# A change to a kernel

A Trainium2 kernel in raw Bass. Each change is traced through the code before it is run; then its result is given, and at the end why.

## The inputs

From the reference program:

~~~python
kernel_name = 'mk_xattn_ffn_d1_seqx_r4_57e658'
~~~

The reference program's inputs, by name, type and shape:

~~~text
x: float32 [4, 512, 256]
ctx_1024: float32 [4, 1601, 256]
L0_xattn_Wq: float32 [256, 256]
L0_xattn_bq: float32 [256]
L0_xattn_Wk: float32 [256, 256]
L0_xattn_bk: float32 [256]
L0_xattn_Wv: float32 [256, 256]
L0_xattn_bv: float32 [256]
L0_xattn_Wo: float32 [256, 256]
L0_xattn_bo: float32 [256]
L0_ffn_gate_w: float32 [8, 256]
L0_ffn_w_up: float32 [8, 768, 256]
L0_ffn_w_down: float32 [8, 256, 384]
L0_ffn_sg_gate: float32 [384, 256]
L0_ffn_sg_up: float32 [384, 256]
L0_ffn_sg_down: float32 [256, 384]
~~~

## The kernel

This version passes the check below. Parts that the changes do not touch are left out, as marked.

~~~python
from contextlib import ExitStack
import concourse.bass as bass
from concourse import mybir
P = 128
F32 = mybir.dt.float32
F32R = mybir.dt.float32r
BF16 = mybir.dt.bfloat16
I32 = mybir.dt.int32
ALU = mybir.AluOpType
ACT = mybir.ActivationFunctionType
AX = mybir.AxisListType
NUM_HEADS = 16
# ... lines 13 to 15 left out
DMA = 16
def build(nc, x, ctxT, wqT, bq, wkT, bk, wvT, bv, woT, bo, gwT, wupT, wdnT, sgT, suT, sdT, out):
    B, S, D = x.shape
    H = NUM_HEADS
    DK = D // H
# ... lines 21 to 23 left out
    C = D // P
    QT = S // P
    N = B * S
    T = N // P
    E = gwT.shape[1]
    HALF = sgT.shape[1]
    M = HALF // P
    TOP_K = 2
    NT = (TOP_K * N + E * (P - 1)) // P
    NT += 1 - NT % 2
    N_SHARED_1 = B - 1
    Z = NT // (4 * (B - 1) + 1)
    assert NT == Z * (4 * (B - 1) + 1) and M == B - 1
    SCALE = float(DK) ** -0.5
    Q_PART = (0, 0, 1, 1, 0, 2)
    K_PART = (0, 1, 0, 1, 2, 0)
    ROWS = DK * len(Q_PART)
    assert S == 512 and D == 256 and H == 2 * HH and ROWS == 96
    with ExitStack() as ctx:
        def sb(name, shape, dt=F32):
# ... lines 44 to 51 stand in the diff
        xs_all = sb("x_res", [P, T, D])
        wdn = sb("w_down", [P, M, E * D])
        wsg = sb("w_sg", [P, C, HALF])
        wsu = sb("w_su", [P, C, HALF])
        wsd = sb("w_sd", [P, M, D])
        gw = sb("gate_w", [P, C, E])
        ident = sb("ident", [P, P])
        identb = sb("identb", [P, P], BF16)
        maskb = sb("maskb", [P, P], BF16)
        beforeb = sb("beforeb", [P, P], BF16)
        onesb = sb("onesb", [P, P], BF16)
# ... lines 63 to 68 stand in the diff
        st_c = sb("st_c", [P, T])
        mean = sb("mean", [P, T])
        rstd = sb("rstd", [P, T])
        std = sb("std", [P, T])
        credit = sb("credit", [P, 4])
        KB = 256
# ... lines 75 to 81 stand in the diff
        ROUTER = 10 * KB
        with nc.sbuf_tensor("router", [P, ROUTER], F32) as router:
            pass
        wup_hi = sb("wup_hi", [P, C, E * 2 * HALF], F32R)
        with nc.sbuf_tensor("wup", [P, C, E * 2 * HALF], F32) as wup:
            pass
        wup_lo = sb("wup_lo", [P, C, E * 2 * HALF], F32R)
        region, size, used = [attention], [REGION], [0]
        def part(words):
            lo = used[0]
            used[0] += words
            assert used[0] <= size[0], used[0] / KB
            return region[0][:, lo:lo + words]
        def parts_of(tensor, words):
            region[0], size[0], used[0] = tensor, words, 0
        xnT = part(C * N).rearrange("p (c n) -> p c n", c=C)
        cT = part(C * N).rearrange("p (c n) -> p c n", c=C)
        pT_at = [sum(HG * (S - P * j) for j in range(k)) for k in range(QT + 1)]
        pT_all = part(pT_at[QT])
        pT = [pT_all[:, pT_at[k]:pT_at[k + 1]].rearrange("p (h q) -> p h q", h=HG) for k in range(QT)]
        qstack = part(2 * HH * S // 2).bitcast(BF16).rearrange("p (a h n) -> p a h n", a=2, h=HH)
        kstack = part(2 * HH * S // 2).bitcast(BF16).rearrange("p (a h n) -> p a h n", a=2, h=HH)
        val = part(2 * S).rearrange("p (a n) -> p a n", a=2)
        rem = part(2 * S).rearrange("p (a n) -> p a n", a=2)
        parts = part(2 * 3 * S // 2).bitcast(BF16).rearrange("p (a i n) -> p a i n", a=2, i=3)
        mneg = part(QT * HG).rearrange("p (k h) -> p k h", k=QT)
        mrem = part(QT * HG).rearrange("p (k h) -> p k h", k=QT)
        mparts = part(QT * 3 * HG // 2).bitcast(BF16).rearrange("p (k i h) -> p k i h", k=QT, i=3)
        mrows = part(S // 2).bitcast(BF16)
        vaug = part(QT * H * 32).rearrange("p (k h w) -> p k h w", k=QT, h=H)
        oT = part(NG * S).rearrange("p (g n) -> p g n", g=NG)
        attn = part(QT * D).rearrange("p (k d) -> p k d", k=QT)
        attnT = part(C * S).rearrange("p (c n) -> p c n", c=C)
        cV = part(C * S).rearrange("p (c n) -> p c n", c=C)
        wq = part(C * D).rearrange("p (c n) -> p c n", c=C)
        wk = part(C * D).rearrange("p (c n) -> p c n", c=C)
        wv = part(C * D).rearrange("p (c n) -> p c n", c=C)
        wo = part(C * D).rearrange("p (c n) -> p c n", c=C)
        bv_bc = part(D)
        bo_bc = part(D)
# ... lines 122 to 131 stand in the diff
        TE = T * E
        parts_of(moe, C * N)
        e_x = part(2 * D).rearrange("p (a d) -> p a d", a=2)
        e_sg = part(2 * HALF).rearrange("p (a d) -> p a d", a=2)
        e_h = part(2 * HALF).rearrange("p (a d) -> p a d", a=2)
# ... lines 137 to 145 stand in the diff
        lg, io, io8, oh1, oh2, ra, rb, rslot = (te() for _ in range(8))
        selb = part(TE // 2).bitcast(BF16).rearrange("p (t e) -> p t e", e=E)
        m1, m2, i1, i2, dl, ex, sm = (part(T) for _ in range(7))
        k128 = part(E * T).rearrange("p (e k) -> p e k", e=E)
        upto = part(E * E).rearrange("p (a b) -> p a b", a=E)
        tot, tiles_of, ends, base = (part(E) for _ in range(4))
        ee = part(E * E).rearrange("p (a b) -> p a b", a=E)
        tio = part(NT * E).rearrange("p (t e) -> p t e", e=E)
        tcmp = part(NT * E).rearrange("p (t e) -> p t e", e=E)
        tnum = part(NT)
        slotf = part(TOP_K * T).rearrange("p (k t) -> p k t", k=TOP_K)
        ld_x = [sem(f"ld_x{b}") for b in range(B)]
# ... lines 158 to 164 stand in the diff
            ("val_ready", "part1_ready", "rem_ready", "part2_ready", "parts_ready"))
        rows_in = [sem("rows_in0"), sem("rows_in1")]
        max_ready, mpart_step, mparts_ready, max_in = (sem(n) for n in
            ("max_ready", "mpart_step", "mparts_ready", "max_in"))
        bo_added = sem("bo_added")
        pv_full, pv_free = sem("pv_full"), sem("pv_free")
        a_full, a_free, b_full, b_free = sem("a_full"), sem("a_free"), sem("b_full"), sem("b_free")
        p_masked, rc_ready, mask_turn = sem("p_masked"), sem("rc_ready"), sem("mask_turn")
        lt_full, lt_read, lg_read, logits_full, route, d_ready, ex_ready, sel_ready, rank_full, slots_ready = (sem(n) for n in
            ("lt_full", "lt_read", "lg_read", "logits_full", "route", "d_ready", "ex_ready", "sel_ready", "rank_full", "slots_ready"))
# ... lines 175 to 180 stand in the diff
            ("e_xt", "e_xTr", "e_up", "e_sgr", "e_hr", "e_ht", "e_hTr", "e_yf", "e_yr"))
        y_in = [sem(f"y_in{i}") for i in range(NYB)]
        comb1, comb2, stored = sem("comb1"), sem("comb2"), sem("stored")
        def heads_in_pair(k):
            return max(2, min(HG, 1024 // ((k + 1) * P)) & ~1)
        def heads_in_bank(k):
            return 1 if k < 2 else min(HG, 512 // (S - k * P))
        R_JOBS = [(k, h, heads_in_pair(k)) for k in range(QT - 1, -1, -1) for h in range(0, HG, heads_in_pair(k))]
        A_GRP = len(R_JOBS)
        A_PRO = 3 + 2 * A_GRP
        A_PER = NG * A_GRP + 2 + 2 + 1 + 1
        A_ALL = A_PRO + B * A_PER - 2 * A_GRP - 3
        S_JOBS = [(k, h, heads_in_bank(k)) for k in range(QT) for h in range(0, HG, heads_in_bank(k))]
        S_N = len(S_JOBS)
        B_SLOT = S_N + 1
        SLOT = [("R", 0), ("PV", 0), ("R", 1), ("PV", 1), ("R", 2),
                ("S", 0), ("R", 3), ("S", 1), ("R", 4), ("S", 2), ("S", 3), ("R", 5), ("S", 4), ("S", 5),
                ("S", 6), ("S", 7), ("PV", 2), ("PV", 3), ("S", 8), ("MAX", 0), ("S", 9), ("S", 10)]
# ... lines 199 to 201 left out
        assert [n for kind, n in SLOT if kind == "R"] == list(range(A_GRP))
        assert [n for kind, n in SLOT if kind == "S"] == list(range(S_N))
# ... lines 204 to 224 left out
        def _(sp):
            x_t = x.rearrange("b (k p) d -> b p k d", p=P)
            def load_x(b):
                sp.dma_start(xs_all[:, b * QT:(b + 1) * QT, :], x_t[b]).then_inc(ld_x[b], DMA)
            def load_ctx(b, done):
                sp.dma_start(cT[:, :, b * S:(b + 1) * S],
                             ctxT[b].rearrange("(c p) n -> p c n", p=P)[:, :, 0:S]).then_inc(done, DMA)
            load_x(0)
            sp.dma_start(wk, wkT.rearrange("(c p) n -> p c n", p=P)).then_inc(ld_k, DMA)
            load_ctx(0, ld_k)
            sp.dma_start(wq, wqT.rearrange("(c p) n -> p c n", p=P)).then_inc(ld_q, DMA)
            sp.dma_start(bqc, bq).then_inc(ld_q, DMA)
            sp.dma_start(bkc, bk).then_inc(ld_q, DMA)
            load_x(1)
            sp.dma_start(wv, wvT.rearrange("(c p) n -> p c n", p=P)).then_inc(ld_v, DMA)
            sp.dma_start(bv_bc, bv.partition_broadcast(P)).then_inc(ld_v, DMA)
            for b in range(2, B):
                load_x(b)
            for b in range(1, B):
                load_ctx(b, ld_ctx)
            sp.dma_start(wo, woT.rearrange("(c p) n -> p c n", p=P)).then_inc(ld_o, DMA)
            sp.dma_start(bo_bc, bo.partition_broadcast(P)).then_inc(ld_o, DMA)
            def stack(half, u):
                for a, (dst, order) in enumerate(((qstack, Q_PART), (kstack, K_PART))):
                    sp.wait_ge(parts_ready, 2 * u + a + 1)
                    for j, part_of in enumerate(order):
                        sp.dma_start(dst[DK * j:DK * (j + 1), half, :, :],
                                     parts[:, a, part_of, :]).then_inc(rows_in[half], DMA)
            def max_rows(g, n):
                sp.wait_ge(b_free, n + 1)
                h = g % 2 * HG
                sp.dma_start(qstack[ROWS:ROWS + 3, g // 2, h:h + HG, :], mrows[0:3 * HG, :]).then_inc(max_in, DMA)
            stack(0, 0)
# ... lines 258 to 264 stand in the diff
                n_b = B_ATT + b * B_PER
                if not final:
                    sp.wait_ge(a_full, A_PRO + b * A_PER - 1)
                    sp.dma_start(cV, ctxT[bass.ds(b + 1, 1)].rearrange("o (c p) n -> p (o c) n", p=P)[:, :, 0:S]
                                 ).then_inc(ld_cv, DMA)
                max_rows(2, n_b + MAX_AT)
                if not final:
                    zero_rows(4 * b + 1)
                    sp.wait_ge(b_full, n_b + B_SLOT)
                    stack(0, 2 * b + 2)
                max_rows(3, n_b + B_SLOT + MAX_AT)
                if final:
                    for w, w_dram in ((wsg, sgT), (wsu, suT), (wsd, sdT), (gw, gwT)):
                        sp.dma_start(w[:], w_dram.rearrange("(c p) n -> p c n", p=P)).then_inc(ld_moe, DMA)
                else:
                    zero_rows(4 * b + 2)
                    zero_rows(4 * b + 3)
                    max_rows(0, n_b + 2 * B_SLOT + MAX_AT)
                    zero_rows(4 * b + 4)
                    sp.wait_ge(b_full, n_b + 3 * B_SLOT)
                    stack(1, 2 * b + 3)
# ... lines 286 to 292 stand in the diff
                batch(b, False)
            batch(B - 1, True)
            sp.wait_ge(a_free, A_ALL)
# ... lines 296 to 322 stand in the diff
            g = nc.gpsimd
            g.memset(ident[:], 0.0).then_inc(pads, 1)
            pool.wait_ge(pads, 1)
            g.affine_select(out=ident[:], in_=ident[:], compare_op=ALU.not_equal, fill=1.0, base=0,
                            pattern=[[-1, P]], channel_multiplier=1).then_inc(consts, 1)
            g.memset(identb[:], 0.0).then_inc(pads, 1)
            g.memset(maskb[:], 0.0).then_inc(pads, 1)
            g.memset(beforeb[:], 0.0).then_inc(pads, 1)
            g.memset(onesb[:], 1.0).then_inc(pads, 1)
            pool.wait_ge(pads, 5)
            g.affine_select(out=identb[:], in_=identb[:], compare_op=ALU.not_equal, fill=1.0, base=0,
                            pattern=[[-1, P]], channel_multiplier=1).then_inc(consts, 1)
            g.affine_select(out=maskb[:], in_=maskb[:], compare_op=ALU.is_ge, fill=MASKED, base=0,
                            pattern=[[-1, P]], channel_multiplier=1).then_inc(consts, 1)
            g.affine_select(out=beforeb[:], in_=beforeb[:], compare_op=ALU.is_ge, fill=1.0, base=0,
                            pattern=[[-1, P]], channel_multiplier=1).then_inc(consts, 1)
            pool.wait_ge(consts, 4)
            g.memset(kstack[ROWS:P], 1.0).then_inc(fills, 1)
# ... lines 341 to 350 stand in the diff
                            bo_bc.rearrange("p (o d) -> p o d", o=1).to_broadcast([P, T, D]),
                            ALU.add).then_inc(bo_added, 1)
            def pool_turn(signal, count):
                pool.wait_ge(signal, count)
                pool.sem_inc(mask_turn)
            def remainders(u):
                for a in range(2):
                    pool_turn(part1_ready, 2 * u + a + 1)
                    g.tensor_tensor(rem[:, a, :], val[:, a, :], parts[:, a, 0, :], ALU.subtract).then_inc(rem_ready, 1)
            def part3(u):
                for a in range(2):
                    pool_turn(part2_ready, 2 * u + a + 1)
                    g.tensor_tensor(parts[:, a, 2, :], rem[:, a, :], parts[:, a, 1, :],
                                    ALU.subtract).then_inc(parts_ready, 1)
            def mask_group(n, last=False, split=None):
                if split is not None:
                    remainders(split)
                for k in range(QT):
                    if k == 2 and split is not None:
                        part3(split)
                    jobs = sum(job[0] <= k for job in S_JOBS)
                    pool_turn(b_free, n + jobs + (1 if jobs > MAX_AT and not last else 0))
                    diag = pT[k][:, :, 0:P]
                    g.affine_select(out=diag, in_=diag, compare_op=ALU.is_ge, fill=0.0, base=0,
                                    pattern=[[0, HG], [1, P]], channel_multiplier=-1).then_inc(p_masked, 1)
            mask_group(B_GRP0)
            with pool.Fori(0, B - 1) as b:
                for s in range(NG):
                    mask_group(B_ATT + b * B_PER + s * B_SLOT, split={0: 2 * b + 2, 2: 2 * b + 3}.get(s))
            for s in range(NG - 1):
                mask_group(B_ATT + (B - 1) * B_PER + s * B_SLOT, last=s == NG - 2)
            pool.wait_ge(a_free, A_ALL)
            g.iota(io, [[0, T], [1, E]], base=0, channel_multiplier=0,
                   allow_small_or_imprecise_dtypes=True).then_inc(rconsts, 1)
            g.iota(io8, [[0, T], [1, E]], base=E, channel_multiplier=0,
                   allow_small_or_imprecise_dtypes=True).then_inc(rconsts, 1)
            g.iota(k128, [[0, E], [P, T]], base=0, channel_multiplier=0,
                   allow_small_or_imprecise_dtypes=True).then_inc(rconsts, 1)
            g.iota(tio, [[1, NT], [0, E]], base=0, channel_multiplier=0,
                   allow_small_or_imprecise_dtypes=True).then_inc(rconsts, 1)
            g.memset(upto, 1.0).then_inc(rconsts, 1)
# ... lines 392 to 412 stand in the diff
            def ln_transposes(b):
                pe.wait_ge(xs_ready, b + 1)
                for c in range(C):
                    for j in range(QT):
                        last = tr(Bk[:, 2 * LN_PAIR[b] + c, j * P:(j + 1) * P],
                                  xs[b % 2][:, j, c * P:(c + 1) * P], ident[:])
                last.then_inc(b_full, 1)
            def rowmax_scores(g, j, n, par):
                pe.wait_ge(a_free, n - 1)
                k, h0, heads = R_JOBS[j]
                w = (k + 1) * P
                in_bank = heads // 2 if k else HG
                for i in range(heads):
                    h = g % 2 * HG + h0 + i
                    dst = pair(A, par)[:, i // in_bank, i % in_bank * w:(i % in_bank + 1) * w]
                    mm(dst, qstack[0:ROWS, g // 2, h, k * P:w], kstack[0:ROWS, g // 2, h, 0:w],
                       start=True, stop=False)
                    last = mm(dst[:, k * P:w], identb[:], maskb[:], start=False, stop=True)
# ... lines 431 to 439 left out
            def scoresT(g, j, n, par):
                pe.wait_ge(b_free, n - 2)
                k, h0, heads = S_JOBS[j]
                w = S - k * P
                for i in range(heads):
                    h = g % 2 * HG + h0 + i
                    last = mm(bank(par)[:, i * w:(i + 1) * w], kstack[0:ROWS + 3, g // 2, h, k * P:(k + 1) * P],
                              qstack[0:ROWS + 3, g // 2, h, k * P:S], start=True, stop=True)
                last.then_inc(b_full, 1)
            def probs_v(g, count, k):
# ... lines 450 to 452 left out
                for h in range(HG):
                    last = mm(pv_bank[32 * h:32 * h + 32, k * P:S], vaug[:, k, HG * g + h, :],
# ... lines 455 to 457 left out
            def project_v(n, par, b, src=cV, tiles=range(QT)):
                if tiles[0] == 0:
                    pe.wait_ge(a_free, n - 1)
                    if src is cV:
                        pe.wait_ge(ld_cv, DMA * b)
                for k in tiles:
                    for c in range(C):
                        last = mm(pair(A, par)[:, k // 2, (k % 2) * D:(k % 2 + 1) * D],
# ... lines 466 to 468 left out
            def project(par, a, half, b):
                w, src = ((wq, xnT), (wk, cT))[a]
                for c in range(C):
                    last = mm(pair(A, par)[:, a, :], w[:, c, half * P:(half + 1) * P],
                              src[:, c, bass.ds(b * S, S)], start=c == 0, stop=c == C - 1)
# ... lines 474 to 477 left out
            pe.wait_ge(consts, 1)
# ... lines 479 to 485 left out
            pe.wait_ge(consts, 4)
            pe.wait_ge(fills, 3)
# ... lines 488 to 498 left out
            def slot(g, count, n_b, par_b, rows=None, projection=None, wait_rows=None,
# ... lines 500 to 506 left out
                for kind, j in SLOT:
                    if kind == "R" and rows:
                        rowmax_scores((g + 1) % NG, j, rows[0] + at + j, rows[1] + at + j)
                    elif kind == "PV" and pv:
                        probs_v((g - 1) % NG, count - 1, j)
                    elif kind == "S":
# ... lines 513 to 516 left out
                    elif kind == "MAX" and rows:
# ... lines 518 to 521 left out
            def ln2_transposes(b):
                pe.wait_ge(xs_ready, B + b + 1)
                for c in range(C):
                    n = B_LN2[b] + c
                    pe.wait_ge(b_free, n - 2)
                    for j in range(QT):
                        last = tr(bank(n)[:, j * P:(j + 1) * P], xn2[:, b * QT + j, c * P:(c + 1) * P], ident[:])
                    last.then_inc(b_full, 1)
            def logits(b):
# ... lines 531 to 535 left out
                for c in range(C):
                    last = mm(LOGITS_IN[b][0:E, :], gw[:, c, :], xn2T[:, c, b * S:(b + 1) * S],
# ... lines 538 to 545 left out
            def batch(b, final):
# ... lines 547 to 555 left out
                for g in range(1, NG):
# ... lines 557 to 561 left out
                    if rows is not None:
                        jobs = A_GRP + (projection is not None)
# ... lines 564 to 604 left out
                for k in range(QT):
                    for c in range(C):
                        last = mm(pair(A, par_a)[:, k // 2, (k % 2) * D:(k % 2 + 1) * D],
# ... lines 608 to 611 left out
            with pe.Fori(0, B - 1) as b:
# ... lines 613 to 615 left out
            def shared_up(b, lo=0, hi=M):
                for m in range(lo, hi):
                    for w, dst in zip((wsg, wsu), gu[m]):
                        for c in range(C):
                            last = mm(dst, w[:, c, m * P:(m + 1) * P], xn2T[:, c, bass.ds(b * S, S)],
                                      start=c == 0, stop=c == C - 1)
                    last.then_inc(s_up, 1)
            def shared_down(b):
                pe.wait_ge(s_yfree, b + 1)
                for m in range(M):
                    pe.wait_ge(s_h, b * M + m + 1)
                    for j in range(QT):
                        last = mm(Bk[:, 2 + j // 2, (j % 2) * D:(j % 2 + 1) * D], sg[:, m, j * P:(j + 1) * P],
# ... lines 629 to 644 left out
            for s in range(1, T):
                mm(rank[:, s:T, :], onesb[:], selb[:, 0:T - s, :], start=False, stop=s == T - 1,
                   skip_group_check=True)
            for t in range(T):
                last = mm(Bk[:, 3, 0:E], onesb[:], selb[:, t, :], start=t == 0, stop=t == T - 1)
            last.then_inc(rank_full, 1)
            shared_up(0, 1)
            pe.wait_ge(slots_ready, TOP_K)
# ... lines 653 to 656 left out
            def rows_t(a):
                for c in range(C):
                    last = tr(Bk[:, 0, c * P:(c + 1) * P], e_x[:, a, c * P:(c + 1) * P], ident[:])
                last.then_inc(e_xt, 1)
            def expert(t):
                return pe.value_load(expert_of[0:1, bass.ds(t, 1)], min_val=0, max_val=E - 1)
            def up(t, a, e):
                pe.wait_ge(e_xTr, t + 1)
                for i in range(2):
                    for c in range(C):
                        cols = bass.ds(e * (2 * HALF) + i * HALF, HALF)
# ... lines 668 to 677 left out
            def down(t, a, e, load=None):
                pe.wait_ge(e_hTr, t + 1)
                pe.wait_ge(e_yr, t + 1)
                for m in range(M):
                    last = mm(Bk[:, 2, 0:D], e_hT[:, a, m, :], wdn[:, m, bass.ds(e * D, D)],
                              start=m == 0, stop=m == M - 1)
                    if m == 1 and load is not None:
                        e_next = expert(load)
                last.then_inc(e_yf, 1)
                return e_next if load is not None else None
            pe.wait_ge(up_lo, SPLITS)
            pe.wait_ge(kept, 1)
            pe.wait_ge(e_in[0], DMA)
            rows_t(0)
            pe.wait_ge(e_in[1], DMA)
# ... lines 693 to 698 left out
            pe.wait_ge(e_in[0], 2 * DMA)
            rows_t(0)
            up(2, 0, expert(2))
            with pe.Fori(0, (NT - 3) // 2) as i:
                t = 2 * i + 1
                for a in (1, 0):
# ... lines 705 to 707 left out
                    pe.wait_ge(e_in[a], DMA * (i + (2 if a else 3)))
# ... lines 709 to 712 left out
            e_last = [expert(t) for t in range(NT - 3, NT)]
            pe.wait_ge(e_hTr, NT - 2)
            hidden_t(NT - 2, 1)
            down(NT - 3, 0, e_last[0])
            pe.wait_ge(e_hTr, NT - 1)
            hidden_t(NT - 1, 0)
            down(NT - 2, 1, e_last[1])
            down(NT - 1, 0, e_last[2])
            pe.wait_ge(e_hTr, NT)
            pe.wait_ge(e_yr, NT + 1)
# ... lines 723 to 726 left out
        def _(act):
# ... lines 728 to 732 left out
            def part1(u, n, w):
                if w is not None:
# ... lines 735 to 742 left out
            def ln_copy(b):
                act.wait_ge(b_full, LN_JOB[b] + 1)
                copy(xnT[:, :, b * S:(b + 1) * S], pair(Bk, LN_PAIR[b])).then_inc(b_free, 1)
# ... lines 746 to 748 left out
            deviations(1, QT, T)
# ... lines 750 to 754 left out
            def exps(n, par, pv=None, rows=True, split=None):
                for j, (k, h, heads) in enumerate(S_JOBS):
# ... lines 757 to 762 left out
                    nc.scalar.activation(pT[k][:, h:h + heads, :], bank(par)[:, 0:heads * (S - k * P)],
                                         ACT.Exp).then_inc(b_free, 1)
                    n, par = n + 1, par + 1
                    if split is not None and (k, h + heads) == (1, HG):
                        part2(split)
                return n, par
            def ln2_copies(b):
                for c in range(C):
                    n = B_LN2[b] + c
                    act.wait_ge(b_full, n + 1)
                    copy(xn2T[:, c, b * S:(b + 1) * S], bank(n)).then_inc(b_free, 1)
# ... lines 774 to 776 left out
            def batch(b, final):
# ... lines 778 to 787 left out
                if final:
                    deviations(2, 0, T - QT)
# ... lines 790 to 805 left out
            with act.Fori(0, B - 1) as b:
# ... lines 807 to 814 left out
            deviations(3, T - QT, T)
# ... lines 816 to 848 left out
            with act.Fori(0, (NT - 3) // 2) as i:
# ... lines 850 to 856 left out
            hidden_t(NT - 2, 1)
            hidden_t(NT - 1, 0)
# ... lines 859 to 861 left out
        def _(dve):
            v = nc.vector
            def moments(i, lo, hi, seen):
# ... lines 865 to 867 left out
                v.tensor_tensor(mean_, me, mo, ALU.add).then_inc(ln_step, 1)
                v.tensor_tensor(c, qe, qo, ALU.add).then_inc(ln_step, 1)
                v.tensor_tensor(a, me, mo, ALU.subtract).then_inc(ln_step, 1)
                dve.wait_ge(ln_step, 5 * i + 3)
                v.scalar_tensor_tensor(out=a, in0=a, scalar=0.25, in1=a, op0=ALU.mult,
                                       op1=ALU.mult).then_inc(ln_step, 1)
                v.tensor_scalar(mean_, mean_, 0.5, None, ALU.mult).then_inc(mean_done, 1)
                v.tensor_scalar(c, c, 1.0 / D, EPS, ALU.mult, ALU.add).then_inc(mean_done, 1)
                dve.wait_ge(ln_step, 5 * i + 4)
                dve.wait_ge(mean_done, 3 * i + 2)
                v.tensor_tensor(a, a, c, ALU.add).then_inc(ln_step, 1)
# ... lines 879 to 881 left out
            def normalised(b, dst):
                for j in range(QT):
                    t = b * QT + j
                    last = v.tensor_scalar(dst(j), xs_all[:, bass.ds(t, 1), :], mean[:, bass.ds(t, 1)],
                                           rstd[:, bass.ds(t, 1)], ALU.subtract, ALU.mult)
# ... lines 887 to 891 left out
            def values(n, half, par):
                dve.wait_ge(a_full, n + 1)
                for a, (bias, scale) in enumerate(((bqc, SCALE), (bkc, 1.0))):
                    last = v.tensor_scalar(val[:, a, :], pair(A, par)[:, a, :], bias[:, half:half + 1], scale,
                                           ALU.add, ALU.mult)
# ... lines 897 to 914 left out
            def add_v(n, par):
                dve.wait_ge(a_full, n + 1)
                vv = pair(A, par).rearrange("p a (k h i) -> p (a k) h i", k=2, h=H)
                bb = bv_bc.rearrange("p (o h i) -> p o h i", o=1, h=H).to_broadcast([P, QT, H, DK])
                v.tensor_tensor(vaug[:, :, :, 0:DK], vv, bb, ALU.add).then_inc(a_free, 1)
            dve.wait_ge(fills, 3)
# ... lines 921 to 924 left out
            moments(1, QT, T, T)
# ... lines 926 to 960 left out
            def batch(b, final):
# ... lines 962 to 973 left out
                if final:
                    moments(2, 0, T - QT, 2 * T - QT)
                    normalised(0, ln2_row(0)).then_inc(xs_ready, 1)
                    normalised(1, ln2_row(1)).then_inc(xs_ready, 1)
                for i in range(2):
# ... lines 979 to 982 left out
                    dve.wait_ge(rc_ready, 2 * b + i + 1)
                    v.tensor_tensor(attn[:, 2 * i:2 * i + 2, :].rearrange("p k (h i) -> p k h i", h=H),
                                    o[:, :, :, 0:DK],
                                    rci.rearrange("p k (h o) -> p k h o", o=1).to_broadcast([P, 2, H, DK]),
                                    ALU.mult).then_inc(a_free, 1)
                    n, par = n + 1, par + 1
                if not final:
                    add_v(n, par)
                    n, par = n + 1, par + 1
                if final:
                    normalised(2, ln2_row(2)).then_inc(xs_ready, 1)
                dve.wait_ge(a_full, n + 1)
                rows = xs_all[:, bass.ds(b * QT, QT), :]
                v.tensor_tensor(rows, pair(A, par).rearrange("p a (k d) -> p (a k) d", k=2), rows,
                                ALU.add).then_inc(a_free, 1)
                dve.wait_ge(a_free, n + 1)
                for j in range(QT):
# ... lines 1000 to 1006 stand in the diff
            batch(B - 1, True)
            moments(3, T - QT, T, 2 * T)
            normalised(3, ln2_row(3)).then_inc(xs_ready, 1)
            steps = [0]
            def link(ins):
                steps[0] += 1
                ins.then_inc(route, 1)
                dve.wait_ge(route, steps[0])
            def over_e(col):
                return col.rearrange("p (t o) -> p t o", o=1).to_broadcast([P, T, E])
            dve.wait_ge(logits_full, 1)
            dve.wait_ge(rconsts, 6)
            v.tensor_copy(lg, A[:, 2, 0:TE].rearrange("p (t e) -> p t e", e=E)).then_inc(lg_read, 1)
            dve.wait_ge(lg_read, 1)
            def shared_h(b, m):
                dve.wait_ge(s_sg, b * M + m + 1)
                up_ = (A[:, 1, :], A[:, 3, :], Bk[:, 1, :])[m]
                v.tensor_tensor(sg[:, m, :], up_, sg[:, m, :], ALU.mult).then_inc(s_h, 1)
            def shared_y(b):
                dve.wait_ge(s_y, b + 1)
                rows = xs_all[:, bass.ds(b * QT, QT), :]
                v.tensor_tensor(rows, Bk[:, 2:4, :].rearrange("p a (k d) -> p (a k) d", k=2), rows,
                                ALU.add).then_inc(s_yfree, 1)
            link(v.tensor_reduce(m1, lg, AX.X, ALU.max))
            link(v.tensor_tensor(ra, lg, over_e(m1), ALU.is_equal))
            link(v.scalar_tensor_tensor(out=ra, in0=ra, scalar=-float(E), in1=io8, op0=ALU.mult, op1=ALU.add))
            link(v.tensor_reduce(i1, ra, AX.X, ALU.min))
            link(v.tensor_tensor(oh1, io, over_e(i1), ALU.is_equal))
            link(v.scalar_tensor_tensor(out=rb, in0=oh1, scalar=LOWEST, in1=lg, op0=ALU.mult, op1=ALU.add))
            link(v.tensor_reduce(m2, rb, AX.X, ALU.max))
            link(v.tensor_tensor(ra, rb, over_e(m2), ALU.is_equal))
            link(v.scalar_tensor_tensor(out=ra, in0=ra, scalar=-float(E), in1=io8, op0=ALU.mult, op1=ALU.add))
# ... lines 1039 to 1044 stand in the diff
            link(v.tensor_tensor(k128, tot.rearrange("p (e o) -> p e o", o=1).to_broadcast([P, E, T]), k128,
                                 ALU.is_gt))
            link(v.tensor_reduce(tiles_of, k128, AX.X, ALU.add))
            link(v.tensor_tensor(ee, tiles_of.rearrange("p (o e) -> p o e", o=1).to_broadcast([P, E, E]), upto,
                                 ALU.mult))
            link(v.tensor_reduce(ends, ee, AX.X, ALU.add))
            link(v.tensor_tensor(base, ends, tiles_of, ALU.subtract))
            link(v.scalar_tensor_tensor(
                out=rslot, in0=base.rearrange("p (o e) -> p o e", o=1).to_broadcast([P, T, E]), scalar=float(P),
                in1=Bk[:, 2, 0:TE].rearrange("p (t e) -> p t e", e=E), op0=ALU.mult, op1=ALU.add))
# ... lines 1055 to 1061 stand in the diff
                v.tensor_copy(slots[:, k, :], slotf[:, k, :]).then_inc(slots_ready, 1)
            dve.wait_ge(ex_ready, 1)
            link(v.tensor_scalar(sm, ex, 1.0, None, ALU.add))
            link(v.reciprocal(wts[:, 0, :], sm))
            v.tensor_tensor(wts[:, 1, :], ex, wts[:, 0, :], ALU.mult).then_inc(wts_ready, 1)
            for b in range(N_SHARED_1):
                for m in range(M):
                    shared_h(b, m)
                shared_y(b)
                for i in SPLIT_AT[b]:
                    dve.wait_ge(up_hi, i + 1)
                    v.tensor_tensor(piece(wup_lo, i), piece(wup, i), piece(wup_hi, i),
                                    ALU.subtract).then_inc(up_lo, 1)
            def rows_lo(t, a):
                dve.wait_ge(e_xhi, t + 1)
                v.tensor_tensor(e_xT_lo[:, a], Bk[:, 0, 0:C * P].rearrange("p (c n) -> p c n", c=C),
                                e_xT_hi[:, a], ALU.subtract).then_inc(e_xTr, 1)
# ... lines 1079 to 1087 stand in the diff
            hidden(0, 0)
# ... lines 1089 to 1112 stand in the diff
                for m in range(M):
                    shared_h(b, m)
                    combine(t)
                    combine(t + 1)
                    t += 2
                shared_y(b)
            dve.wait_ge(s_yfree, B + 1)
            for t in range(t, T):
                combine(t)
def kernel(x, ctx_1024, L0_xattn_Wq, L0_xattn_bq, L0_xattn_Wk, L0_xattn_bk, L0_xattn_Wv, L0_xattn_bv,
           L0_xattn_Wo, L0_xattn_bo, L0_ffn_gate_w, L0_ffn_w_up, L0_ffn_w_down, L0_ffn_sg_gate,
           L0_ffn_sg_up, L0_ffn_sg_down):
    import numpy as np
    import concourse.bacc as bacc
    from concourse.bass_utils import run_bass_kernel_spmd
    def by_half(a):
        return np.transpose(np.reshape(a, (-1, 2, NUM_HEADS // 2, a.shape[-1] // NUM_HEADS)),
                            (0, 1, 3, 2)).reshape(-1, a.shape[-1])
# ... lines 1131 to 1146 left out
    aps = {k: nc.dram_tensor(f"in_{k}", a.shape, mybir.dt.from_np(a.dtype), kind="ExternalInput").ap()
           for k, a in arrays.items()}
    out = nc.dram_tensor("out", x.shape, mybir.dt.from_np(np.dtype(x.dtype)), kind="ExternalOutput").ap()
# ... lines 1150 to 1152 left out
~~~

## The check

Each version is built for the chip and then run in the instruction-level simulator with its race detector on. The run must end, and the outputs must be finite and agree with the reference within bounds. A version can fail by a data race, a semaphore race, a deadlock, NaN or inf, wrong values, a read of memory that it has not written, or a refusal by the build. The simulator fills memory that was never written with NaN and refuses most reads of bytes that still belong to an earlier tile.

## Change 1, to the kernel above

~~~diff
--- before.py
+++ after.py
@@ -44,8 +44,9 @@
             return ctx.enter_context(nc.sbuf_tensor(name, shape, dt))
         def sem(name):
             return ctx.enter_context(nc.semaphore(name))
-        xg = nc.dram_tensor("x_by_slot", (NT * P, D), F32, kind="Internal").ap()
-        yg = nc.dram_tensor("y_by_slot", (NT * P, D), F32, kind="Internal").ap()
+        XW = D + 2
+        xg = nc.dram_tensor("x_by_slot", (NT * P, XW), F32, kind="Internal").ap()
+        yc = nc.dram_tensor("y_by_choice", (3 * N + P, D), F32, kind="Internal").ap()
         A = ctx.enter_context(nc.psum_tensor("set_a", [P, 4, 512], F32))
         Bk = ctx.enter_context(nc.psum_tensor("set_b", [P, 4, 512], F32))
         pv_bank = Bk[:, 3, :]
@@ -63,6 +64,10 @@
         slots = sb("slots", [P, TOP_K, T], I32)
         wts = sb("wts", [P, TOP_K, T])
         expert_of = sb("expert_of", [P, NT], I32)
+        expert_f = sb("expert_f", [P, NT])
+        e_who = sb("e_who", [P, 2, 2])
+        e_second = sb("e_second", [P, 2])
+        e_dst = sb("e_dst", [P, 2], I32)
         stats = sb("stats", [P, T, 6])
         st_a = sb("st_a", [P, T])
         st_b = sb("st_b", [P, T])
@@ -75,7 +80,7 @@
         REGION = 140 * KB
         with nc.sbuf_tensor("attention", [P, REGION], F32) as attention:
             pass
-        MOE = 38 * KB
+        MOE = 39 * KB
         moe = sb("moe", [P, MOE])
         e_xT_hi = sb("e_xT_hi", [P, 2, C, P], F32R)
         e_xT_lo = sb("e_xT_lo", [P, 2, C, P], F32R)
@@ -122,10 +127,10 @@
         rc = part(QT * H).rearrange("p (k h) -> p k h", k=QT)
         bqc = part(2)
         bkc = part(2)
-        zeros = part(D)
+        zeros = part(XW)
         xs = [attn, attnT.rearrange("p c (k d) -> p (c k) d", d=D)]
         parts_of(moe, MOE)
-        xn2 = part(T * D).rearrange("p (t d) -> p t d", t=T)
+        xn2 = part(T * XW).rearrange("p (t d) -> p t d", t=T)
         xn2T = part(C * N).rearrange("p (c n) -> p c n", c=C)
         sg = part(M * S).rearrange("p (m n) -> p m n", m=M)
         lgT = [sg[0:E, b % M, :] for b in range(B)]
@@ -137,9 +142,8 @@
         e_hT = part(2 * M * P).rearrange("p (a c n) -> p a c n", a=2, c=M)
         e_y = part(2 * D).rearrange("p (a d) -> p a d", a=2)
         NYB = 4
-        yb = xn2T[:, 0, 0:3 * S].rearrange("p (k n) -> p k n", k=3 * S // D)
-        yb = [[yb[:, 2 * a + k, :] for k in range(TOP_K)] for a in range(3)]
-        yb += [[xn2T[:, 1, k * D:(k + 1) * D] for k in range(TOP_K)]]
+        yb = [xn2T[:, 0, a * S:(a + 1) * S].rearrange("p (k d) -> p k d", k=TOP_K) for a in range(3)]
+        yb += [xn2T[:, 1, 0:S].rearrange("p (k d) -> p k d", k=TOP_K)]
         parts_of(router, ROUTER)
         def te():
             return part(TE).rearrange("p (t e) -> p t e", e=E)
@@ -158,7 +162,7 @@
         ld_k, ld_q, ld_ctx, ld_v, ld_o, ld_cv, ld_moe, ld_up = (sem(n) for n in
             ("ld_k", "ld_q", "ld_ctx", "ld_v", "ld_o", "ld_cv", "ld_moe", "ld_up"))
         zero_ready, xg_zeroed = sem("zero_ready"), sem("xg_zeroed")
-        consts, pads, fills = sem("consts"), sem("pads"), sem("fills")
+        consts, pads, fills, pad_rows = sem("consts"), sem("pads"), sem("fills"), sem("pad_rows")
         st_done, ln_step, std_ready, xs_ready = sem("st_done"), sem("ln_step"), sem("std_ready"), sem("xs_ready")
         mean_done, kept, xnT_ready = sem("mean_done"), sem("kept"), sem("xnT_ready")
         val_ready, part1_ready, rem_ready, part2_ready, parts_ready = (sem(n) for n in
@@ -175,6 +179,8 @@
         rconsts, scattered = sem("rconsts"), sem("scattered")
         s_up, s_sg, s_h, s_y, s_yfree = (sem(n) for n in ("s_up", "s_sg", "s_h", "s_y", "s_yfree"))
         e_in = [sem("e_in0"), sem("e_in1")]
+        who_in = [sem("who_in0"), sem("who_in1")]
+        second, dst_ready = sem("second"), sem("dst_ready")
         e_out = [sem("e_out0"), sem("e_out1")]
         up_hi, up_lo, wts_ready, e_xhi = (sem(n) for n in ("up_hi", "up_lo", "wts_ready", "e_xhi"))
         e_xt, e_xTr, e_up, e_sgr, e_hr, e_ht, e_hTr, e_yf, e_yr = (sem(n) for n in
@@ -258,7 +264,7 @@
             stack(1, 1)
             def zero_rows(piece):
                 sp.dma_start(xg[bass.ds(piece * Z * P, Z * P), :].rearrange("(t p) d -> p t d", p=P),
-                             zeros.rearrange("p (o d) -> p o d", o=1).to_broadcast([P, Z, D])
+                             zeros.rearrange("p (o d) -> p o d", o=1).to_broadcast([P, Z, XW])
                              ).then_inc(xg_zeroed, DMA)
             max_rows(0, MAX_0)
             def batch(b, final):
@@ -286,7 +292,7 @@
                     max_rows(1, n_b + 3 * B_SLOT + MAX_AT)
                     sp.dma_start(wdn[:, bass.ds(b, 1), :], wdnT[bass.ds(b * P, P)].rearrange("p (o n) -> p o n", o=1)
                                  ).then_inc(ld_moe, DMA)
-            sp.wait_ge(fills, 2)
+            sp.wait_ge(pad_rows, 1)
             zero_rows(0)
             max_rows(1, B_GRP0 + MAX_AT)
             with sp.Fori(0, B - 1) as b:
@@ -296,27 +302,37 @@
             for c in range(C):
                 sp.dma_start(wup[:, c, :], wupT[c * P:(c + 1) * P]).then_inc(ld_up, DMA)
             xg_t = xg.rearrange("(t p) d -> t p d", p=P)
-            yg_t = yg.rearrange("(t p) d -> t p d", p=P)
             sp.wait_ge(scattered, DMA * TOP_K * T)
             for a in range(2):
-                sp.dma_start(e_x[:, a, :], xg_t[a]).then_inc(e_in[a], DMA)
+                sp.dma_start(e_x[:, a, :], xg_t[a][:, 0:D]).then_inc(e_in[a], DMA)
+            for a in range(2):
+                sp.dma_start(e_who[:, a, :], xg_t[a][:, D:XW]).then_inc(who_in[a], DMA)
             for t in range(2, 5):
                 sp.wait_ge(e_xt, t - 1)
-                sp.dma_start(e_x[:, t % 2, :], xg_t[t]).then_inc(e_in[t % 2], DMA)
+                sp.dma_start(e_x[:, t % 2, :], xg_t[t][:, 0:D]).then_inc(e_in[t % 2], DMA)
             with sp.Fori(0, (NT - 5) // 2) as i:
                 for a in (1, 0):
                     t = 2 * i + (1 if a else 2)
                     sp.wait_ge(e_xt, t + 3)
-                    sp.dma_start(e_x[:, a, :], xg[bass.ds((t + 4) * P, P), :]).then_inc(e_in[a], DMA)
-                    sp.wait_ge(e_yr, t + 1)
-                    sp.dma_start(yg[bass.ds((t - 1) * P, P), :], e_y[:, 1 - a, :]).then_inc(e_out[1 - a], DMA)
-            for t in range(NT - 5, NT):
-                sp.wait_ge(e_yr, t + 2)
-                sp.dma_start(yg_t[t], e_y[:, t % 2, :]).then_inc(e_out[t % 2], DMA)
+                    sp.dma_start(e_x[:, a, :], xg[bass.ds((t + 4) * P, P), 0:D]).then_inc(e_in[a], DMA)
+                    sp.wait_ge(dst_ready, t)
+                    sp.dma_start(e_who[:, 1 - a, :], xg[bass.ds((t + 1) * P, P), D:XW]).then_inc(who_in[1 - a], DMA)
+            for t in range(NT - 3, NT):
+                sp.wait_ge(dst_ready, t - 1)
+                sp.dma_start(e_who[:, t % 2, :], xg_t[t][:, D:XW]).then_inc(who_in[t % 2], DMA)
+            def results_in(t):
+                sp.dma_start(yb[t % NYB], yc[0:TOP_K * N].rearrange("(k t p) d -> t p k d", k=TOP_K, p=P)[t]
+                             ).then_inc(y_in[t % NYB], DMA)
+            for a in range(2):
+                sp.wait_ge(e_out[a], DMA * ((NT - a + 1) // 2))
             o_t = out.rearrange("b (k p) d -> (b k) p d", p=P)
+            for t in range(NYB):
+                results_in(t)
             for t in range(T):
                 sp.wait_ge(comb2, t + 1)
                 sp.dma_start(o_t[t], xs_all[:, t, :]).then_inc(stored, DMA)
+                if t + NYB < T:
+                    results_in(t + NYB)
             sp.wait_ge(stored, DMA * T)
         @block.gpsimd
         def _(pool):
@@ -341,10 +357,11 @@
             pool.wait_ge(fills, 1)
             g.memset(zeros, 0.0).then_inc(fills, 1)
             g.memset(vaug, 1.0).then_inc(fills, 1)
+            pool.wait_ge(fills, 2)
+            g.iota(zeros[:, D:D + 1], [[0, 1]], base=2 * N, channel_multiplier=1,
+                   allow_small_or_imprecise_dtypes=True).then_inc(pad_rows, 1)
             g.memset(credit[:, 0:1], 0.0).then_inc(s_yfree, 1)
             g.memset(credit[:, 1:2], 0.0).then_inc(e_yr, 1)
-            g.memset(credit[:, 2:3], 0.0).then_inc(e_out[0], DMA)
-            g.memset(credit[:, 3:4], 0.0).then_inc(e_out[1], DMA)
             pool.wait_ge(ld_o, DMA * 2)
             pool.wait_ge(xs_ready, B)
             g.tensor_tensor(xs_all[:], xs_all[:],
@@ -392,21 +409,26 @@
             pool.wait_ge(rconsts, 5)
             g.affine_select(out=upto, in_=upto, compare_op=ALU.is_ge, fill=0.0, base=0,
                             pattern=[[1, E], [-1, E]], channel_multiplier=0).then_inc(rconsts, 1)
+            g.iota(xn2[:, :, D:D + 1], [[P, T], [0, 1]], base=0, channel_multiplier=1,
+                   allow_small_or_imprecise_dtypes=True).then_inc(rconsts, 1)
+            pool.wait_ge(rconsts, 7)
             pool.wait_ge(xg_zeroed, DMA * (NT // Z))
             pool.wait_ge(slots_ready, TOP_K)
             for t in range(T):
                 for k in range(TOP_K):
                     g.indirect_dma_start(xg, bass.IndirectOffsetOnAxis(slots[:, k, t:t + 1], 0),
                                          xn2[:, t, :], None).then_inc(scattered, DMA)
-            for a in range(2):
-                pool.wait_ge(e_out[a], DMA * ((NT - a + 1) // 2 + 1))
-            for t in range(T):
-                if t >= NYB:
-                    pool.wait_ge(comb2, t - NYB + 1)
-                for k in range(TOP_K):
-                    g.indirect_dma_start(yb[t % NYB][k], None, yg,
-                                         bass.IndirectOffsetOnAxis(slots[:, k, t:t + 1], 0)
-                                         ).then_inc(y_in[t % NYB], DMA)
+            def rows_out(t, a, before):
+                if before is not None:
+                    pool.wait_ge(*before)
+                pool.wait_ge(dst_ready, t + 1)
+                pool_turn(e_yr, t + 2)
+                g.indirect_dma_start(yc, bass.IndirectOffsetOnAxis(e_dst[:, a:a + 1], 0),
+                                     e_y[:, a, :], None).then_inc(e_out[a], DMA)
+            rows_out(0, 0, None)
+            with pool.Fori(0, (NT - 1) // 2) as i:
+                rows_out(2 * i + 1, 1, (e_out[0], DMA * (i + 1)))
+                rows_out(2 * i + 2, 0, (e_out[1], DMA * (i + 1)))
         @block.tensor
         def _(pe):
             mm, tr = nc.tensor.matmul, nc.tensor.transpose
@@ -1000,7 +1022,7 @@
                     v.bn_stats(stats[:, bass.ds(b * QT + j, 1), :],
                                xs_all[:, bass.ds(b * QT + j, 1), :]).then_inc(st_done, 1)
             def ln2_row(b):
-                return lambda j: xn2[:, b * QT + j:b * QT + j + 1, :]
+                return lambda j: xn2[:, b * QT + j:b * QT + j + 1, 0:D]
             dve.wait_ge(bo_added, 1)
             with dve.Fori(0, B - 1) as b:
                 batch(b, False)
@@ -1039,6 +1061,7 @@
             link(v.tensor_reduce(i2, ra, AX.X, ALU.min))
             link(v.tensor_tensor(oh2, io, over_e(i2), ALU.is_equal))
             v.tensor_tensor(dl, m2, m1, ALU.subtract).then_inc(d_ready, 1)
+            link(v.tensor_copy(xn2[:, :, D + 1:D + 2], i1.rearrange("p (t o) -> p t o", o=1)))
             v.tensor_tensor(selb, oh1, oh2, ALU.add).then_inc(sel_ready, 1)
             dve.wait_ge(rank_full, 1)
             link(v.tensor_copy(tot, Bk[:, 3, 0:E]))
@@ -1055,7 +1078,8 @@
             link(v.tensor_tensor(tcmp, ends.rearrange("p (o e) -> p o e", o=1).to_broadcast([P, NT, E]), tio,
                                  ALU.is_le))
             link(v.tensor_reduce(tnum, tcmp, AX.X, ALU.add))
-            v.tensor_scalar(expert_of[:], tnum, float(E - 1), None, ALU.min).then_inc(kept, 1)
+            link(v.tensor_scalar(expert_f[:], tnum, float(E - 1), None, ALU.min))
+            v.tensor_copy(expert_of[:], expert_f[:]).then_inc(kept, 1)
             for k, oh in enumerate((oh1, oh2)):
                 link(v.tensor_tensor(oh, oh, rslot, ALU.mult))
                 link(v.tensor_reduce(slotf[:, k, :], oh, AX.X, ALU.add))
@@ -1079,9 +1103,16 @@
             def hidden(t, a):
                 dve.wait_ge(e_sgr, t + 1)
                 v.tensor_tensor(e_h[:, a, :], A[:, 2 * a + 1, 0:HALF], e_sg[:, a, :], ALU.mult).then_inc(e_hr, 1)
-            def result(t, a, i):
+            def result(t, a, i, wait=True):
+                if wait:
+                    dve.wait_ge(e_out[a], DMA * i)
+                dve.wait_ge(who_in[a], DMA * (i + 1))
+                v.tensor_scalar(e_second[:, a:a + 1], e_who[:, a, 1:2], expert_f[:, bass.ds(t, 1)], float(N),
+                                ALU.not_equal, ALU.mult).then_inc(second, 1)
+                dve.wait_ge(second, t + 1)
+                v.tensor_tensor(e_dst[:, a:a + 1], e_second[:, a:a + 1], e_who[:, a, 0:1],
+                                ALU.add).then_inc(dst_ready, 1)
                 dve.wait_ge(e_yf, t + 1)
-                dve.wait_ge(e_out[a], DMA * (i + 1))
                 v.tensor_copy(e_y[:, a, :], Bk[:, 2, 0:D]).then_inc(e_yr, 1)
             rows_lo(0, 0)
             rows_lo(1, 1)
@@ -1089,24 +1120,27 @@
             hidden(1, 1)
             rows_lo(2, 0)
             hidden(2, 0)
-            with dve.Fori(0, (NT - 3) // 2) as i:
+            def pair_of_tiles(i, wait):
                 t = 2 * i + 1
                 rows_lo(t + 2, 1)
-                result(t - 1, 0, i)
+                result(t - 1, 0, i, wait)
                 hidden(t + 2, 1)
                 rows_lo(t + 3, 0)
-                result(t, 1, i)
+                result(t, 1, i, wait)
                 hidden(t + 3, 0)
+            pair_of_tiles(0, False)
+            with dve.Fori(1, (NT - 3) // 2) as i:
+                pair_of_tiles(i, True)
             result(NT - 3, 0, (NT - 3) // 2)
             result(NT - 2, 1, (NT - 3) // 2)
             result(NT - 1, 0, (NT - 1) // 2)
             def combine(t):
-                dve.wait_ge(y_in[t % NYB], DMA * TOP_K * (t // NYB + 1))
+                dve.wait_ge(y_in[t % NYB], DMA * (t // NYB + 1))
                 row = xs_all[:, t, :]
-                v.scalar_tensor_tensor(out=row, in0=yb[t % NYB][0], scalar=wts[:, 0, t:t + 1], in1=row,
+                v.scalar_tensor_tensor(out=row, in0=yb[t % NYB][:, 0, :], scalar=wts[:, 0, t:t + 1], in1=row,
                                        op0=ALU.mult, op1=ALU.add).then_inc(comb1, 1)
                 dve.wait_ge(comb1, t + 1)
-                v.scalar_tensor_tensor(out=row, in0=yb[t % NYB][1], scalar=wts[:, 1, t:t + 1], in1=row,
+                v.scalar_tensor_tensor(out=row, in0=yb[t % NYB][:, 1, :], scalar=wts[:, 1, t:t + 1], in1=row,
                                        op0=ALU.mult, op1=ALU.add).then_inc(comb2, 1)
             t = 0
             for b in range(N_SHARED_1, B):
~~~

### Trace

1. Hunks in order.
- `xg` widens to `XW = D + 2`. `yg` becomes `yc`, `3N + P` rows.
- New `expert_f`, `e_who`, `e_second`, `e_dst`. `MOE` goes 38 to 39 KB.
- `zeros` and `xn2` take `XW` words per row. `yb` becomes four `[P,2,D]` views.
- New semaphores `pad_rows`, `who_in`, `second`, `dst_ready`.
- SP: `zero_rows` writes XW, the wait is on `pad_rows`, `e_who` loads replace the `yg` stores, and `results_in` loads plainly.
- Pool: iota into `zeros` and `xn2`, the `e_out` credits go, scatters by `e_dst` replace the gathers.
- DVE: `ln2_row` slice, copy of `i1`, `expert_f`, a longer `result`, a peeled first pair, new counts in `combine`.

2. Constants. `normalised(3, ...)` and `M == B - 1` give B=4, M=3, HALF=384, N=2048, T=16. With E=8, NT = (4096+1016)//128 = 39, odd, and Z = 3. There are 13 zero pieces: 0, then 4b+1..4b+4 for b=0..2.

3. Does `attention` still fit? Words: xnT, cT 8192; pT 4·1280=5120 (13312); qstack, kstack 8192 (21504); val, rem 2048; parts 1536 (25088); mneg, mrem, mparts 56; mrows 256 (25400); vaug, oT 4096 (29496); attn, attnT, cV 3072; wq..wo 2048 (34616); bv_bc, bo_bc 512; rc 64; bqc, bkc 4 (35196); zeros 258, so 35454. The limit is 35840. `moe` holds 4128+4096+1536 = 9760 of 9984. Fits.

4. What do the moved views alias? `xn2` now ends at word 4128, 32 words into `cT` batch 0. Those words belong to row t=15, whose columns 0:D are written by `normalised(3, ...)` after `batch(B - 1, True)`. `xn2T` ends at 8224, 32 words into `pT[0]`. Only c=1, b=3 lands there (7712..8223), copied after the transposes of batch 3, which need `xs_ready` B+4, after all PV work. `sg` (8224..9759) stays inside `pT[0]`. No earlier live reader is touched.

5. Later tensors shift by 1 KiB. `router` is now words 11008..13568, but about 2200 are used, so its used part ends before qstack at 13312. `wup_hi` moves with it. `wup` is words 23296..35584, now covering all of `zeros`. Is the `zeros` read over before the `wup` load? The old span, ending at 35328, already took in part of it. The last `zero_rows(4 * b + 4)` is followed on SP by `stack` and `max_rows(1, ...)`, whose `rows_in` and `max_in` completions feed the attention leading to `a_free`. The Trainium skill's DMA page says a completed later descriptor implies the earlier ones on that queue finished reading, and only reading matters here. The engine spans of these DMAs are not fully settled by it, yet a whole batch of attention lies between. Low risk. Total SBUF is about 52 + 140 KiB, well under 208.

6. `zeros` initialisation. Fills increments are kstack (waited at 1), zeros, vaug, all issued by Pool. `pool.wait_ge(fills, 2)` precedes the iota on column D. Could vaug supply the 2? It follows the zeros memset on a FIFO engine. SP waits `pad_rows` 1. Row p then carries 2N+p and 0.

7. Who writes `xn2[:, :, D:XW]` before the scatter? Column D: Pool iota, value 128t+p, waited by `rconsts` 7. Column D+1: the linked copy of `i1`, before `slots_ready`, which Pool awaits. `i1` is min of io8 − E at the maximum, so the first expert index. Columns 0:D come from DVE. The iota can run beside `normalised(3, ...)`, on different bytes of each row. DVE's wait at `rconsts` 6 is met by six in-order increments; the seventh can only follow.

8. Destinations. A real row gets token + N·(i1 ≠ expert of tile), which is the k·N + token layout that `results_in` reads with `(k t p) d`. A token's two experts differ, so each row below 2N is written once. Pad rows get 2N+p or 3N+p, at most 3N+127, inside `3N+P`. Within a tile a pad's p equals its row in the tile, so no duplicates inside one DMA. Between tiles pad rows repeat; are the scatters ordered? Tile 1 waits `e_out[0]` ≥ 16, tile 2 waits `e_out[1]` ≥ 16, tile 37 (i=18) waits 304, tile 38 waits 304 on the other. All are serial, and no two DMAs share an `e_out` in flight.

9. `result` counts. Tile 0: no e_out wait, `who_in[0]` 16, `second` 1, `dst_ready` 1, `e_yf` 1. Tile 1 likewise on buffer 1. i=1: tile 2 waits `e_out[0]` 16, so tile 0's scatter has finished reading `e_y` and `e_dst`. i=17: tiles 34 and 35 wait 272, seventeen earlier ones each. Tail: tile 36 uses i=18, 288; tile 37, 288; tile 38 uses 19, 304. All agree. `e_second` is read only after `second` ≥ t+1.

10. `e_who` refill. i=0, a=1: t=1, wait `dst_ready` 1, load tile 2 into buffer 0; tile 0 was consumed. a=0: t=2, wait 2, load tile 3 into buffer 1. Last i=16 loads tiles 34, 35. Then 36 waits 35, 37 waits 36, 38 waits 37. `who_in` totals are 20 and 19, matching `i + 1`. One load per semaphore is in flight.

11. Cycle? Tile t's `result` needs `e_out` of t−2, which needs `e_yr` and `dst_ready` of t−2 and, by `before`, `e_out` of earlier tiles. SP's wait for `dst_ready` t precedes the load of `e_x` t+5; DVE at `result(t−1)` needs `e_x` up to t+2, already issued. Pool's `pool_turn(e_yr, t + 2)` counts the remaining credit plus t+1 results. For tile 38 it is 40 = 39+1. No cycle shows. With the `e_out` credits gone, every wait on it (Pool, DVE, SP) uses uncredited counts.

12. Ending. SP waits `e_out[0]` 16·20 and `e_out[1]` 16·19, then loads four results. `yb` covers xn2T batches 0..2 at c=0 and 0 at c=1; shared batch 3 reads only columns 3S on, and the shared work of 0..2 precedes the expert results on DVE. `results_in(t + 4)` follows `comb2` ≥ t+1, so the buffer has been read. `combine` waits 16·(t//4+1), one DMA per turn. Consistent.

13. Legality. `tensor_scalar` takes a `[P,1]` fp32 pointer and an immediate. `e_dst` is an int32 output of exact small sums, at most 6271. `expert_f[:, bass.ds(t, 1)]` has the form of `mean[:, bass.ds(t, 1)]`. Scatters come from Pool, SBUF to DRAM. The iotas write small exact values.

14. Weighing. No counted wait disagrees and no new byte is read before it is written. The riskiest new access is the repeated pad rows in `yc`, closed by `rows_out(2 * i + 1, 1, (e_out[0], DMA * (i + 1)))` and its partner. What remains is the wider `wup` over `zeros` overlap and the interleaved `xn2` column write. The forecast is a pass.

Verdict before the run: it passes the check (chance of passing: 83 in 100).

### Result

The version passed the check.

## Why change 1 passed

A near version failed with a data race:

~~~text
RaceCondition: Single-core race (core 0)
READ(moe) without proper synchronization with prior op WRITE(moe) which is Pool instruction #118, but this READ is only synchronized with Pool instructions through #117. The current op is SDMA packets on SWDGE queue 0 (qPoolDynamic) engines 0,1,2,3,4,5,6,7,8,9,10,11,12,13,14,15 (#0 on engine 0).
Prior Instruction I-608 :  PL Iota out=[dt.float32@moe_set+256:[[9984, 128], [258, 16]]] pattern=[[128, 16], [0, 1]] base=0 channel_multiplier=1  update:S[rconsts]++1
[cut]
~~~

From that version to this one (the hunks that bear on the fault; 4 others are left out):

~~~diff
--- before.py
+++ after.py
@@ -414,4 +412,5 @@
             g.iota(xn2[:, :, D:D + 1], [[P, T], [0, 1]], base=0, channel_multiplier=1,
                    allow_small_or_imprecise_dtypes=True).then_inc(rconsts, 1)
+            pool.wait_ge(rconsts, 7)
             pool.wait_ge(xg_zeroed, DMA * (NT // Z))
             pool.wait_ge(slots_ready, TOP_K)
@@ -420,14 +419,15 @@
                     g.indirect_dma_start(xg, bass.IndirectOffsetOnAxis(slots[:, k, t:t + 1], 0),
                                          xn2[:, t, :], None).then_inc(scattered, DMA)
-            pool.wait_ge(rconsts, 7)
-            def rows_out(t, a):
+            def rows_out(t, a, before):
+                if before is not None:
+                    pool.wait_ge(*before)
                 pool.wait_ge(dst_ready, t + 1)
                 pool_turn(e_yr, t + 2)
                 g.indirect_dma_start(yc, bass.IndirectOffsetOnAxis(e_dst[:, a:a + 1], 0),
                                      e_y[:, a, :], None).then_inc(e_out[a], DMA)
+            rows_out(0, 0, None)
             with pool.Fori(0, (NT - 1) // 2) as i:
-                rows_out(2 * i, 0)
-                rows_out(2 * i + 1, 1)
-            rows_out(NT - 1, 0)
+                rows_out(2 * i + 1, 1, (e_out[0], DMA * (i + 1)))
+                rows_out(2 * i + 2, 0, (e_out[1], DMA * (i + 1)))
         @block.tensor
         def _(pe):
~~~

The easiest place to break is the new Pool iota into column D of `xn2`. The SWDGE scatters of `xn2[:, t, :]` read it a few lines later. `pool.wait_ge(rconsts, 7)` before the loop closes this: four iotas, the `upto` memset and the `affine_select` give 6, and only the new iota gives 7.

The near version issued the scatters first and had that wait after them. Its message names Iota I-608, `[[9984, 128], [258, 16]]` at offset 256: 9984 words is `MOE`, 258 is `XW` and 256 is D. It says the read is synchronized only through Pool #117. That is likely the `affine_select`, reached through DVE's `dve.wait_ge(rconsts, 6)` and then `slots_ready`.

The deciding rule is the message's: a DMA needs the producing Pool instruction's completion, not its place in the queue. The Trainium skill's GPSIMD page agrees that completion gates only what waits on the semaphore.

The near version also lacked the alternating `before` waits that order scatters sharing pad rows of `yc`. Its message is cut and shows nothing on these, so that hazard is not run. Here `(e_out[0], DMA * (i + 1))` and its partner order them.

The trace in hindsight. The forecast was right. Step 7 decided it: column D "waited by `rconsts` 7", recounted as 4 + 1 + 1 + 1. Step 14 ranked the `yc` pad rows as riskiest; the near run instead failed at the iota that step 7 closes.

Recounted: `zeros` ends at 35454 of 35840, `moe` holds 9760 of 9984, tiles 37 and 38 both wait for 304, `e_out` ends at 320 and 304, and `e_yr` reaches 40.

Step 2's E=8 is that of `L0_ffn_gate_w`, float32 [8, 256]; 7 would also give NT = 39. Step 5's ordering of the last `zeros` read before the `wup` load was left partly open; the checker reported no race there, which settles nothing about the chip.

To carry over. When a Pool compute instruction is added that writes bytes a later Pool-issued DMA reads, recount its semaphore and check that the wait including its own increment stands before the DMA, not after.
